# A change to a kernel

A Trainium2 kernel in Tile for eight cores. Each change is traced through the code before it is run; then its result is given, and at the end why.

## The inputs

From the reference program:

~~~python
kernel_name = 'mk_perceiver_d1_seqx_r4_036f2e'
~~~

The reference program's inputs, by name, type and shape, before any split over the cores:

~~~text
x: bfloat16 [1, 128, 512]
ctx_2048: bfloat16 [1, 12544, 512]
mask_BxSxS2_ff0: bfloat16 [1, 128, 12544]
L0_xattn_wq: bfloat16 [512, 512]
L0_xattn_bq: bfloat16 [512]
L0_xattn_wk: bfloat16 [512, 512]
L0_xattn_bk: bfloat16 [512]
L0_xattn_wv: bfloat16 [512, 512]
L0_xattn_bv: bfloat16 [512]
L0_xattn_wo: bfloat16 [512, 512]
L0_xattn_bo: bfloat16 [512]
L0_attn_Wq: bfloat16 [512, 256]
L0_attn_Wk: bfloat16 [512, 256]
L0_attn_Wkg1: bfloat16 [512, 16]
L0_attn_Wkg2: bfloat16 [16, 256]
L0_attn_bkg2: bfloat16 [256]
L0_attn_Wv: bfloat16 [512, 512]
L0_attn_Wg: bfloat16 [512, 512]
L0_attn_bg: bfloat16 [512]
L0_attn_Wo: bfloat16 [512, 512]
L0_ffn_gate_w: bfloat16 [16, 512]
L0_ffn_wg: bfloat16 [16, 512, 256]
L0_ffn_wu: bfloat16 [16, 512, 256]
L0_ffn_wd: bfloat16 [16, 256, 512]
~~~

## The kernel

This version passes the check below.

~~~python
from contextlib import ExitStack
import concourse.bass as bass
import concourse.tile as tile
from concourse import mybir
F32 = mybir.dt.float32
BF16 = mybir.dt.bfloat16
ALU = mybir.AluOpType
ACTF = mybir.ActivationFunctionType
AX = mybir.AxisListType
ENG = mybir.EngineType
MAGIC = 12582912.0
SHIFT = 40.0
NK = 1568
NT = 13
KT = [(i * 128, 128) for i in range(12)] + [(1536, 32)]
LEAD = 4
GROUPS = [list(range(8))]
A8 = ("core_a", "core_b", "hbm")
SET_EXPLN = "natural_log_exp_and_others"
SET_TANH = "exp_and_others"
def input_shard_spec():
    return {
        "ctx_2048": (None, A8, None),
        "mask_BxSxS2_ff0": (None, None, A8),
        "L0_attn_Wq": (None, A8),
        "L0_attn_Wk": (None, A8),
        "L0_attn_Wv": (None, A8),
        "L0_attn_Wg": (None, A8),
        "L0_attn_Wkg2": (None, A8),
        "L0_attn_bkg2": (A8,),
        "L0_attn_bg": (A8,),
        "L0_attn_Wo": (A8, None),
        "L0_ffn_wg": (A8, None, None),
        "L0_ffn_wu": (A8, None, None),
        "L0_ffn_wd": (A8, None, None),
    }
def kernel(tc: tile.TileContext, ins: dict, outs: list) -> None:
    nc = tc.nc
    V, S, P, G = nc.vector, nc.scalar, nc.tensor, nc.gpsimd
    SY = nc.sync
    out = outs[0]
    pid = nc.partition_id()
    with ExitStack() as es:
        const = es.enter_context(tc.sbuf_pool(name="const", bufs=1))
        tmp = es.enter_context(tc.sbuf_pool(name="tmp", bufs=2))
        wk_ps = es.enter_context(tc.psum_pool(name="wkps", bufs=2))
        ats = ExitStack()
        s_pool = ats.enter_context(tc.psum_pool(name="sps", bufs=1))
        o_pool = ats.enter_context(tc.psum_pool(name="ops", bufs=1))
        es.enter_context(tc.manual_schedule(engines={ENG.PE, ENG.DVE, ENG.Activation, ENG.Pool, ENG.SP}))
        def ct(shape, dt, name):
            return const.tile(shape, dt, name=name)
        rot = {"i": 0, "wide": True}
        def ps(shape, dt):
            if rot["wide"]:
                rot["i"] += 1
                k = rot["i"] % 8
                if k < 4:
                    return s_pool.tile(shape, dt, name="pt", tag=f"s{k}")
                if k < 6:
                    return o_pool.tile(shape, dt, name="pt", tag=f"o{k - 4}")
            return wk_ps.tile(shape, dt, name="pt", tag="w")
        x_bf = ct([128, 512], BF16, "x_bf")
        wn = {nm: ct([128, 4, 512], BF16, nm + "_n") for nm in ("wq", "wo")}
        wT = {nm: ct([128, 4, 512], BF16, "T_" + nm) for nm in ("wq", "wk", "wv", "wo")}
        ctx = ins["ctx_2048"][0]
        mask = ins["mask_BxSxS2_ff0"][0]
        mkT = ct([128, 12, 128], BF16, "mkT")
        m_tail = ct([128, 32], BF16, "m_tail")
        brow = ct([8, 128], BF16, "brow")
        cparts = []
        def load_w(eng, nm):
            eng.dma_start(wn[nm][:], ins["L0_xattn_" + nm].rearrange("(a p) c -> p a c", p=128))
        def load_ctxT(a, b):
            t = ct([128, 4, b - a], BF16, f"ctxT{a}")
            SY.dma_start_transpose(t[:], ctx[a:b, :])
            cparts.append((a, b, t))
        def cT(k0, n):
            for a, b, t in cparts:
                if a <= k0 < b:
                    return t[:, :, k0 - a : k0 - a + n]
        SY.dma_start_transpose(wT["wk"][:], ins["L0_xattn_wk"][:, :])
        S.dma_start(brow[0:4], ins["L0_xattn_bq"].rearrange("(a p) -> a p", p=128))
        S.dma_start(brow[4:8], ins["L0_xattn_bk"].rearrange("(a p) -> a p", p=128))
        S.dma_start(x_bf[:], ins["x"][0])
        S.preload_act_table_set(SET_EXPLN)
        load_ctxT(0, 128)
        load_ctxT(128, 512)
        load_w(SY, "wq")
        SY.dma_start_transpose(wT["wv"][:], ins["L0_xattn_wv"][:, :])
        SY.dma_start_transpose(mkT[:], mask[:, 0:1536])
        load_ctxT(512, 1024)
        load_ctxT(1024, NK)
        SY.dma_start(m_tail[:], mask[:, 1536:NK])
        load_w(SY, "wo")
        bvo = ct([1, 2, 512], BF16, "bvo")
        SY.dma_start(bvo[:, 0, :], ins["L0_xattn_bv"][:].unsqueeze(0))
        SY.dma_start(bvo[:, 1, :], ins["L0_xattn_bo"][:].unsqueeze(0))
        gqk = ct([128, 4, 2, 32], BF16, "gqk")
        SY.dma_start(gqk[:, :, 0, :], ins["L0_attn_Wq"].rearrange("(a p) c -> p a c", p=128))
        SY.dma_start(gqk[:, :, 1, :], ins["L0_attn_Wk"].rearrange("(a p) c -> p a c", p=128))
        gvg = ct([128, 4, 2, 64], BF16, "gvg")
        SY.dma_start(gvg[:, :, 0, :], ins["L0_attn_Wv"].rearrange("(a p) c -> p a c", p=128))
        SY.dma_start(gvg[:, :, 1, :], ins["L0_attn_Wg"].rearrange("(a p) c -> p a c", p=128))
        wkg1 = ct([128, 4, 16], BF16, "wkg1")
        SY.dma_start(wkg1[:], ins["L0_attn_Wkg1"].rearrange("(a p) c -> p a c", p=128))
        wkg2 = ct([16, 32], BF16, "wkg2")
        SY.dma_start(wkg2[:], ins["L0_attn_Wkg2"][:, :])
        bkg2 = ct([32, 1], BF16, "bkg2")
        SY.dma_start(bkg2[:], ins["L0_attn_bkg2"].rearrange("(p a) -> p a", a=1), allow_slow_non_contiguous=True)
        bg_c = ct([64, 1], BF16, "bg_c")
        SY.dma_start(bg_c[:], ins["L0_attn_bg"].rearrange("(p a) -> p a", a=1), allow_slow_non_contiguous=True)
        gwo = ct([64, 512], BF16, "gwo")
        SY.dma_start(gwo[:], ins["L0_attn_Wo"][:, :])
        gate_n = ct([16, 512], BF16, "gate_n")
        SY.dma_start(gate_n[:], ins["L0_ffn_gate_w"][:, :])
        ewg = ct([128, 2, 4, 256], BF16, "ewg")
        ewu = ct([128, 2, 4, 256], BF16, "ewu")
        ewd = ct([128, 2, 2, 512], BF16, "ewd")
        for e in range(2):
            SY.dma_start(ewg[:, e], ins["L0_ffn_wg"][e].rearrange("(a p) i -> p a i", p=128))
            SY.dma_start(ewu[:, e], ins["L0_ffn_wu"][e].rearrange("(a p) i -> p a i", p=128))
            SY.dma_start(ewd[:, e], ins["L0_ffn_wd"][e].rearrange("(a p) h -> p a h", p=128))
        ident = ct([128, 128], BF16, "ident")
        G.memset(ident[:], 1.0)
        G.affine_select(out=ident[:], in_=ident[:], compare_op=ALU.is_equal, fill=0.0, base=0, pattern=[[-1, 128]], channel_multiplier=1)
        identf = ct([128, 128], F32, "identf")
        G.tensor_copy(identf[:], ident[:])
        Vt = ct([128, 13, 16, 33], BF16, "Vt")
        G.memset(Vt[:, :, :, 32:33], 1.0)
        triu = ct([128, 128], BF16, "triu")
        G.memset(triu[:], 1.0)
        G.affine_select(out=triu[:], in_=triu[:], compare_op=ALU.is_ge, fill=0.0, base=0, pattern=[[1, 128]], channel_multiplier=-1)
        def ln_stats(src, n):
            st = tmp.tile([n, 6], F32, name="lnst", tag="lnst")
            V.bn_stats(st[:], src)
            mv = tmp.tile([n, 2], F32, name="lnmv", tag="lnmv")
            V.bn_aggr(mv[:], st[:])
            rs = tmp.tile([n, 1], F32, name="lnrs", tag="lnrs")
            S.activation(rs[:], mv[:, 1:2], ACTF.Ln, bias=1e-5)
            S.activation(rs[:], rs[:], ACTF.Exp, scale=-0.5)
            return mv, rs
        def absmax(dst, src):
            V.tensor_reduce(out=dst, in_=src, axis=AX.X, op=ALU.max, apply_absolute_value=True)
        def scale_inv(s, inv):
            V.tensor_scalar(s, s, 1.0 / 127.0, 1e-8, ALU.mult, ALU.max)
            V.reciprocal(inv, s)
        def quant2(dst, t, eng=None):
            (eng or V).tensor_scalar(dst, t, MAGIC, 127.0, ALU.subtract, ALU.min)
        def evac_clip(dst, src):
            V.tensor_scalar(dst, src, -127.0, None, ALU.max)
        def transpose_w(wnat, wT, kc, ev):
            pt = ps([128, 4, 128], BF16)
            for a in range(4):
                P.transpose(pt[:, a, :], wnat[:, a, kc * 128 : (kc + 1) * 128], ident[:])
            ev(wT[:, kc, :].rearrange("p (a q) -> p a q", a=4), pt[:])
        KTt = ct([128, 4, NK], BF16, "KTt")
        em = ct([128, 13, 128], BF16, "em")
        bcol = ct([128, 8], F32, "bcol")
        def stage_em(g):
            if g < 3:
                S.activation(em[:, 4 * g : 4 * g + 4, :], mkT[:, 4 * g : 4 * g + 4, :], ACTF.Exp)
            else:
                pm = ps([32, 128], BF16)
                P.transpose(pm[:], m_tail[:], ident[:])
                S.activation(em[:32, 12, :], pm[:], ACTF.Exp)
        def mm_K(t):
            k0, n = KT[t]
            pt = ps([128, 4, 128], F32)
            for g in range(4):
                for kc in range(4):
                    P.matmul(pt[:, g, :n], wT["wk"][:, kc, g * 128 : (g + 1) * 128], cT(k0, n)[:, kc, :], start=(kc == 0), stop=(kc == 3))
            return pt
        def ev_K(t, pt, eng=None):
            k0, n = KT[t]
            if eng is S:
                for g in range(4):
                    S.activation(KTt[:, g, k0 : k0 + n], pt[:, g, :n], ACTF.Identity, bias=bcol[:, 4 + g : 5 + g])
                return
            V.tensor_tensor(KTt[:, :, k0 : k0 + n], pt[:, :, :n], bcol[:, 4:8].unsqueeze(2).to_broadcast([128, 4, n]), ALU.add)
        def mm_V(t):
            k0, n = KT[t]
            pt = ps([128, 16, 32], F32)
            for kc in range(4):
                P.matmul(pt[:n].rearrange("p h d -> p (h d)"), cT(k0, n)[:, kc, :], wT["wv"][:, kc, :], start=(kc == 0), stop=(kc == 3))
            return pt
        def ev_V(t, pt, eng=None):
            k0, n = KT[t]
            if eng is S:
                S.copy(Vt[:n, t, :, 0:32], pt[:n])
            else:
                V.tensor_copy(Vt[:n, t, :, 0:32], pt[:n])
        pt = ps([128, 128], F32)
        for _ in range(44):
            P.matmul(pt[:], ident[:], ident[:], start=True, stop=True)
        sw_q = ct([128, 4], F32, "sw_q")
        iw_q = ct([128, 4], F32, "iw_q")
        wqt = ct([128, 4, 512], F32, "wqt")
        wqz = ct([128, 4, 512], BF16, "wqz")
        xqT = ct([128, 4, 128], BF16, "xqT")
        sxb = ct([128, 128], F32, "sxb")
        xn = ct([128, 512], F32, "xn")
        xq = ct([128, 512], BF16, "xq")
        sx = ct([128, 1], F32, "sx")
        ix = ct([128, 1], F32, "ix")
        def wq_scale(a):
            S.activation(wqt[:, a, :], wn["wq"][:, a, :], ACTF.Copy, scale=iw_q[:, a : a + 1], bias=MAGIC)
        pK0 = mm_K(0)
        pt = ps([128, 8], BF16)
        P.transpose(pt[:], brow[:], ident[:8, :8])
        mv, rs = ln_stats(x_bf[:], 128)
        V.tensor_copy(bcol[:], pt[:])
        V.tensor_scalar(xn[:], x_bf[:], mv[:, 0:1], rs[:], ALU.subtract, ALU.mult)
        absmax(sx[:], xn[:])
        scale_inv(sx[:], ix[:])
        ev_K(0, pK0, S)
        V.tensor_scalar(xn[:], xn[:], ix[:], MAGIC, ALU.mult, ALU.add)
        quant2(xq[:], xn[:])
        for a in range(2):
            absmax(sw_q[:, a : a + 1], wn["wq"][:, a, :])
        scale_inv(sw_q[:, 0:2], iw_q[:, 0:2])
        ev_K(1, mm_K(1), S)
        ev_K(2, mm_K(2), S)
        wq_scale(0)
        wq_scale(1)
        for a in range(2, 4):
            absmax(sw_q[:, a : a + 1], wn["wq"][:, a, :])
        scale_inv(sw_q[:, 2:4], iw_q[:, 2:4])
        G.tensor_scalar(wqt[:, 2, :], wn["wq"][:, 2, :], iw_q[:, 2:3], MAGIC, ALU.mult, ALU.add)
        V.tensor_scalar(wqt[:, 3, :], wn["wq"][:, 3, :], iw_q[:, 3:4], MAGIC, ALU.mult, ALU.add)
        for a in (0, 1, 3, 2):
            quant2(wqz[:, a, :], wqt[:, a, :])
        pK3 = mm_K(3)
        pt = ps([128, 4, 128], BF16)
        for a in range(4):
            P.transpose(pt[:, a, :], xq[:, a * 128 : (a + 1) * 128], ident[:])
        evac_clip(xqT[:], pt[:])
        pt = ps([128, 128], F32)
        P.matmul(pt[:], sx[:].to_broadcast([128, 128]), identf[:], start=True, stop=True)
        V.tensor_copy(sxb[:], pt[:])
        ev_K(3, pK3, S)
        ev_V(0, mm_V(0), S)
        ev_V(1, mm_V(1), S)
        ev_V(2, mm_V(2), S)
        for kc in range(4):
            transpose_w(wqz, wT["wq"], kc, evac_clip)
        pV3 = mm_V(3)
        ev_V(3, pV3, S)
        stage_em(0)
        pq = ps([128, 4, 128], F32)
        for g in range(4):
            for kc in range(4):
                P.matmul(pq[:, g, :], wT["wq"][:, kc, g * 128 : (g + 1) * 128], xqT[:, kc, :], start=(kc == 0), stop=(kc == 3))
        qf = ct([128, 4, 128], F32, "qf")
        QT = ct([128, 4, 128], BF16, "QT")
        for g in range(4):
            V.scalar_tensor_tensor(qf[:, g, :], pq[:, g, :], sw_q[:, g : g + 1], sxb[:], ALU.mult, ALU.mult)
            S.activation(QT[:, g, :], qf[:, g, :], ACTF.Identity, bias=bcol[:, g : g + 1])
        pK4 = mm_K(4)
        ev_K(4, pK4)
        rot["wide"] = False
        scale = float(1.0 / (32.0 ** 0.5))
        o_ps = [o_pool.tile([128, 264], F32, name=f"o_ps{i}", tag=f"o{i}") for i in range(2)]
        prs = [ct([128, 4, 4, 128], BF16, f"pr{i}") for i in range(2)]
        def stage_PV(t):
            k0, n = KT[t]
            pr = prs[t % 2]
            for j in range(4):
                for g in range(4):
                    h = 4 * g + j
                    P.matmul(
                        o_ps[h // 8][:, (h % 8) * 33 : (h % 8) * 33 + 33],
                        pr[:n, j, g, :],
                        Vt[:n, t, h, :],
                        start=(t == 0 and j == 0 and g % 2 == 0),
                        stop=(t == NT - 1),
                        skip_group_check=True,
                    )
        sw_o = ct([128, 4], F32, "sw_o")
        iw_o = ct([128, 4], F32, "iw_o")
        woz = ct([128, 4, 512], BF16, "woz")
        def wo_abs(a):
            absmax(sw_o[:, a : a + 1], wn["wo"][:, a, :])
        def wo_q(a):
            G.tensor_scalar(wqt[:, a, :], wn["wo"][:, a, :], iw_o[:, a : a + 1], MAGIC, ALU.mult, ALU.add)
            quant2(woz[:, a, :], wqt[:, a, :])
            V.tensor_scalar(woz[:, a, :], woz[:, a, :], -127.0, None, ALU.max)
            SY.dma_start_transpose(wT["wo"][:, :, a * 128 : (a + 1) * 128], woz[:, a, :])
        swoq = ct([128, 128], F32, "swoq")
        xbq = ct([128, 128], F32, "xbq")
        bvq = ct([128, 128], F32, "bvq")
        ones_r = ct([1, 32], BF16, "ones_r")
        G.memset(ones_r[:], 1.0)
        sel32 = ct([128, 32], BF16, "sel32")
        selp = ct([128, 32], BF16, "selp")
        a16 = ct([128, 32], F32, "a16")
        amat = ct([128, 128], F32, "amat")
        mask4 = ct([128, 4], F32, "mask4")
        qsel = ct([128, 4, 16], F32, "qsel")
        def fill_const():
            with nc.allow_low_precision(reason="0/1 selection"):
                V.tensor_reduce(out=sel32[:, 0:16], in_=ident[:].rearrange("p (r t) -> p t r", t=16), axis=AX.X, op=ALU.add)
            V.tensor_copy(sel32[:, 16:32], sel32[:, 0:16])
            for i in range(2):
                V.tensor_copy(selp[:, 16 * i : 16 * i + 16], ident[:, bass.ds(pid * 16, 16)])
            V.tensor_reduce(out=a16[:], in_=identf[:].rearrange("p (g u) -> p u g", u=32), axis=AX.X, op=ALU.add)
            V.tensor_reduce(out=mask4[:], in_=identf[:].rearrange("p (g u) -> p g u", u=32), axis=AX.X, op=ALU.add)
            V.tensor_tensor(qsel[:], a16[:, 0:16].unsqueeze(1).to_broadcast([128, 4, 16]), mask4[:].unsqueeze(2).to_broadcast([128, 4, 16]), ALU.mult)
            V.tensor_copy(amat[:].rearrange("p (b t) -> p b t", t=16), a16[:, 0:16].unsqueeze(1).to_broadcast([128, 8, 16]))
        def fill_xb():
            pt = ps([128, 2, 128], F32)
            for g in range(4):
                q = slice(32 * g, 32 * g + 32)
                P.matmul(pt[q, 0, :], ones_r[:], bvo[:, 0, g * 128 : (g + 1) * 128], start=True, stop=True, tile_position=(0, 32 * g))
                P.matmul(pt[q, 1, :], ones_r[:], bvo[:, 1, g * 128 : (g + 1) * 128], start=True, stop=False, tile_position=(0, 32 * g))
                P.matmul(pt[q, 1, :], selp[:], x_bf[:, g * 128 : (g + 1) * 128], start=False, stop=True, tile_position=(0, 32 * g))
            V.tensor_copy(bvq[:], pt[:, 0, :])
            V.tensor_copy(xbq[:], pt[:, 1, :])
        gateT = ct([128, 4, 16], BF16, "gateT")
        wkg = ct([128, 4, 32], BF16, "wkg")
        wkg1T = ct([16, 512], BF16, "wkg1T")
        def fill_misc1():
            pt = ps([128, 128], F32)
            for g in range(4):
                P.matmul(pt[32 * g : 32 * g + 32, :], sw_o[:, g : g + 1].to_broadcast([128, 32]), identf[:], start=True, stop=True, tile_position=(0, 32 * g))
            V.tensor_copy(swoq[:], pt[:])
        def fill_misc2():
            pt = ps([128, 4, 16], BF16)
            for a in range(4):
                P.transpose(pt[:, a, :], gate_n[:, a * 128 : (a + 1) * 128], ident[:16, :16])
            S.copy(gateT[:], pt[:])
        def fill_misc4():
            pt = ps([16, 4, 128], BF16)
            for a in range(4):
                P.transpose(pt[:, a, :], wkg1[:, a, :], ident[:])
            S.copy(wkg1T[:], pt[:].rearrange("p a c -> p (a c)"))
        def fill_misc3():
            pt = ps([128, 4, 32], F32)
            for a in range(4):
                P.matmul(pt[:, a, :], wkg1T[:, a * 128 : (a + 1) * 128], wkg2[:], start=True, stop=True)
            S.copy(wkg[:], pt[:])
        bkc = ct([32, 1], F32, "bkc")
        bgc = ct([64, 1], F32, "bgc")
        ones64 = ct([64, 1], F32, "ones64")
        G.memset(ones64[:], 1.0)
        mvv = ct([128, 4], F32, "mvv")
        def fill_small():
            V.tensor_copy(bkc[:], bkg2[:])
            V.tensor_copy(bgc[:], bg_c[:])
            V.tensor_reduce(out=mvv[:], in_=gvg[:, :, 0, :], axis=AX.X, op=ALU.add)
            V.tensor_scalar(mvv[:], mvv[:], 1.0 / 64, None, ALU.mult)
            V.tensor_tensor(gvg[:, :, 0, :], gvg[:, :, 0, :], mvv[:].unsqueeze(2).to_broadcast([128, 4, 64]), ALU.subtract)
        fillers = {
            0: fill_const,
            1: fill_xb,
            2: lambda: wo_abs(0),
            3: lambda: wo_abs(1),
            4: lambda: wo_abs(2),
            5: lambda: (wo_abs(3), scale_inv(sw_o[:], iw_o[:])),
            6: lambda: (wo_q(0), wo_q(1)),
            7: lambda: (wo_q(2), wo_q(3), fill_misc1()),
            8: fill_misc2,
            10: fill_misc4,
            11: fill_misc3,
            9: fill_small,
        }
        pieces = []
        def add_tile(u):
            k0, n = KT[u]
            box = {}
            def piece_K(g):
                if g == 0:
                    box["K"] = ps([128, 4, 128], F32)
                for kc in range(4):
                    P.matmul(box["K"][:, g, :n], wT["wk"][:, kc, g * 128 : (g + 1) * 128], cT(k0, n)[:, kc, :], start=(kc == 0), stop=(kc == 3))
                if g == 3:
                    return lambda: ev_K(u, box["K"])
            def piece_V(kc):
                if kc == 0:
                    box["V"] = ps([128, 16, 32], F32)
                P.matmul(box["V"][:n].rearrange("p h d -> p (h d)"), cT(k0, n)[:, kc, :], wT["wv"][:, kc, :], start=(kc == 0), stop=(kc == 3))
                if kc == 3:
                    ev_V(u, box["V"])
            pieces.extend([lambda g=g: piece_K(g) for g in range(4)] + [lambda k=k: piece_V(k) for k in range(4)])
        for u in range(LEAD, NT):
            add_tile(u)
        flat = pieces[4:]
        n_loop = NT - 1
        total = len(flat)
        for t in range(NT):
            k0, n = KT[t]
            pr = prs[t % 2]
            sps = [s_pool.tile([128, 4, 128], F32, name="pt", tag=f"s{j}") for j in range(4)]
            for g in range(4):
                for j in range(4):
                    P.matmul(sps[j][:n, g, :], KTt[32 * j : 32 * j + 32, g, k0 : k0 + n], QT[32 * j : 32 * j + 32, g, :], start=True, stop=True)
            def ex(j):
                S.activation(pr[:n, j], sps[j][:n], ACTF.Exp, bias=-SHIFT, scale=scale)
            def mul(j):
                (G if j == 0 else V).tensor_tensor(pr[:n, j], pr[:n, j], em[:n, t, :].unsqueeze(1).to_broadcast([n, 4, 128]), ALU.mult)
            cnt = (total * (t + 1)) // n_loop - (total * t) // n_loop if t < n_loop else 0
            done = {"i": 0}
            def run(upto):
                while done["i"] < cnt * upto // 4 and flat:
                    f = flat.pop(0)()
                    done["i"] += 1
                    if f:
                        f()
            ex(0)
            run(1)
            if t >= 1:
                stage_PV(t - 1)
            ex(1)
            mul(0)
            run(2)
            ex(2)
            mul(1)
            run(3)
            ex(3)
            mul(2)
            run(4)
            mul(3)
            if t % 4 == 0 and t // 4 + 1 < 4:
                stage_em(t // 4 + 1)
            if t in fillers:
                fillers[t]()
        stage_PV(NT - 1)
        o_sb = ct([128, 528], BF16, "o_sb")
        S.copy(o_sb[:, 0:264], o_ps[0][:])
        V.tensor_copy(o_sb[:, 264:528], o_ps[1][:])
        ats.close()
        tps = es.enter_context(tc.psum_pool(name="tps", bufs=6))
        def ps(shape, dt):
            return tps.tile(shape, dt, name="pt", tag="t")
        def a2a(dst, src):
            with tc.collective(replica_groups=GROUPS, shared_outs=[dst[:]], sems=1) as cc:
                inc = cc.remote_dma_broadcast_einops(dst[:], src[:], remote_sem=cc.sems[0], rearrange="R (S t) f -> S (R t) f", sizes={"S": 8})
                cc.wait_inc(cc.sems[0], inc, acquire=[dst[:]])
        def gather(dst, src):
            with tc.collective(replica_groups=GROUPS, shared_outs=[dst[:]], sems=1) as cc:
                inc = cc.remote_dma_broadcast_einops(dst[:], src[:], remote_sem=cc.sems[0], repeat="R p f -> S p R f")
                cc.wait_inc(cc.sems[0], inc, acquire=[dst[:]])
        wtile = wk_ps.tile([128, 128], F32, name="pt", tag="w")
        def warm(n):
            for _ in range(n):
                P.matmul(wtile[:], ident[:], ident[:], start=True, stop=True, skip_group_check=True)
        def quad_sum(rx, n):
            pt = ps([128, n], F32)
            for g in range(4):
                P.matmul(pt[32 * g : 32 * g + 32, :], sel32[:], rx[:, g * n : (g + 1) * n], start=True, stop=True, tile_position=(0, 32 * g))
            return pt
        o_rx = ct([128, 528], BF16, "o_rx")
        a2a(o_rx, o_sb)
        warm(14)
        po = quad_sum(o_rx, 132)
        warm(20)
        po = po[:].rearrange("p (h d) -> p h d", d=33)
        rl = ct([128, 4], F32, "rl")
        oo = ct([128, 128], F32, "oo")
        V.reciprocal(rl[:], po[:, :, 32])
        V.tensor_tensor(oo[:].rearrange("p (h d) -> p h d", d=32), po[:, :, 0:32], rl[:].unsqueeze(2).to_broadcast([128, 4, 32]), ALU.mult)
        V.tensor_tensor(oo[:], oo[:], bvq[:], ALU.add)
        so = ct([128, 1], F32, "so")
        io = ct([128, 1], F32, "io")
        so4 = ct([128, 4], F32, "so4")
        absmax(so[:], oo[:])
        V.tensor_scalar(so4[:], mask4[:], so[:], None, ALU.mult)
        pt = ps([128, 4], F32)
        P.matmul(pt[:], amat[:], so4[:], start=True, stop=True)
        warm(18)
        V.tensor_reduce(out=so[:], in_=pt[:], axis=AX.X, op=ALU.max)
        scale_inv(so[:], io[:])
        V.tensor_scalar(oo[:], oo[:], io[:], MAGIC, ALU.mult, ALU.add)
        oq = ct([128, 128], BF16, "oq")
        quant2(oq[:], oo[:])
        oqT = ct([128, 128], BF16, "oqT")
        pt = ps([128, 128], BF16)
        P.transpose(pt[:], oq[:], ident[:])
        evac_clip(oqT[:], pt[:])
        warm(4)
        pt = ps([128, 128], F32)
        for kc in range(4):
            for g in range(4):
                P.matmul(pt[32 * g : 32 * g + 32, :], oqT[:, 32 * kc : 32 * kc + 32], wT["wo"][:, kc, g * 128 : (g + 1) * 128], start=(kc == 0), stop=(kc == 3), tile_position=(0, 32 * g), skip_group_check=True)
        x1 = ct([128, 128], F32, "x1")
        V.scalar_tensor_tensor(x1[:], pt[:], so[:], swoq[:], ALU.mult, ALU.mult)
        V.tensor_tensor(x1[:], x1[:], xbq[:], ALU.add)
        def ln_gather(src, nm):
            st = ct([128, 6], F32, nm + "st")
            V.bn_stats(st[:], src[:])
            st4 = ct([128, 4, 6], F32, nm + "st4")
            warm(14)
            V.tensor_tensor(st4[:], mask4[:].unsqueeze(2).to_broadcast([128, 4, 6]), st[:].unsqueeze(1).to_broadcast([128, 4, 6]), ALU.mult)
            pt = ps([128, 24], F32)
            P.matmul(pt[:], amat[:], st4[:].rearrange("p g s -> p (g s)"), start=True, stop=True)
            mv = ct([128, 2], F32, nm + "mv")
            V.bn_aggr(mv[:], pt[:])
            rs = ct([128, 1], F32, nm + "rs")
            S.activation(rs[:], mv[:, 1:2], ACTF.Ln, bias=1e-5)
            S.activation(rs[:], rs[:], ACTF.Exp, scale=-0.5)
            nrm = ct([128, 128], BF16, nm + "n")
            warm(14)
            V.tensor_scalar(nrm[:], src[:], mv[:, 0:1], rs[:], ALU.subtract, ALU.mult)
            pt = ps([128, 4, 32], BF16)
            P.transpose(pt[:].rearrange("p g u -> p (g u)"), nrm[:], ident[:])
            if nm == "n2":
                S.preload_act_table_set(SET_TANH)
            snd = ct([128, 64], BF16, nm + "s")
            V.tensor_copy(snd[:].rearrange("p (g t) -> p g t", t=16), pt[:, :, 0:16])
            warm(18)
            rcv = ct([128, 8, 64], BF16, nm + "r")
            gather(rcv, snd)
            return rcv[:].rearrange("p r (g t) -> p g r t", g=4)
        nT = ln_gather(x1, "n1")
        pz = ps([32, 128], F32)
        for kc in range(4):
            P.matmul(pz[:], wkg[:, kc, :], nT[:, kc], start=(kc == 0), stop=(kc == 3))
        pg = ps([64, 128], F32)
        pv = ps([64, 128], F32)
        pqk = ps([32, 2, 128], F32)
        for dst, w, i in ((pg, gvg, 1), (pqk, gqk, 1), (pqk, gqk, 0), (pv, gvg, 0)):
            for kc in range(4):
                P.matmul(dst[:, i, :] if dst is pqk else dst[:], w[:, kc, i, :], nT[:, kc], start=(kc == 0), stop=(kc == 3))
        az = ct([32, 128], F32, "az")
        zm = ct([32, 128], F32, "zm")
        gg = ct([64, 128], F32, "gg")
        sg = ct([64, 128], F32, "sg")
        S.activation(az[:], pz[:], ACTF.Abs, bias=bkc[:])
        V.tensor_scalar(zm[:], pz[:], bkc[:], 0.0, ALU.add, ALU.min)
        V.tensor_scalar(gg[:], pg[:], bgc[:], None, ALU.add)
        S.activation(az[:], az[:], ACTF.Exp, scale=-1.0)
        S.activation(az[:], az[:], ACTF.Ln, bias=1.0)
        S.activation(sg[:], gg[:], ACTF.Exp, scale=-1.0)
        gkc = ct([32, 128], F32, "gkc")
        V.tensor_tensor_scan(gkc[:], zm[:], az[:], 0.0, ALU.add, ALU.subtract)
        ep = ct([32, 128], F32, "ep")
        en = ct([32, 128], F32, "en")
        S.activation(en[:], gkc[:], ACTF.Exp, scale=-1.0 / 16)
        V.tensor_scalar(sg[:], sg[:], 3e38, None, ALU.min)
        S.activation(ep[:], gkc[:], ACTF.Exp, scale=1.0 / 16)
        qd = ct([32, 128], BF16, "qd")
        kd = ct([32, 128], BF16, "kd")
        V.scalar_tensor_tensor(kd[:], pqk[:, 1, :], 0.125, en[:], ALU.mult, ALU.mult)
        S.activation(sg[:], sg[:], ACTF.Ln, bias=1.0)
        V.tensor_tensor(qd[:], pqk[:, 0, :], ep[:], ALU.mult)
        S.activation(sg[:], sg[:], ACTF.Exp, scale=-1.0)
        vT = ct([64, 128], BF16, "vT")
        V.tensor_copy(vT[:], pv[:])
        pt = ps([128, 64], BF16)
        P.transpose(pt[:], vT[:], ident[:64, :64])
        vv = ct([128, 64], BF16, "vv")
        S.copy(vv[:], pt[:])
        warm(2)
        pa = ps([128, 128], F32)
        P.matmul(pa[:], kd[:], qd[:], start=True, stop=True)
        AT = ct([128, 128], BF16, "AT")
        V.tensor_tensor(AT[:], pa[:], triu[:], ALU.mult)
        V.tensor_tensor(sg[:], sg[:], gg[:], ALU.mult)
        warm(5)
        pot = ps([64, 128], F32)
        P.matmul(pot[:], vv[:], AT[:], start=True, stop=True)
        pot2 = ps([64, 128], F32)
        P.matmul(pot2[:], vv[:], AT[:], start=True, stop=True)
        ogT = ct([64, 128], BF16, "ogT")
        V.tensor_tensor(ogT[:], pot[:], sg[:], ALU.mult)
        sq = ct([64, 128], F32, "sq")
        va = ct([128, 1], F32, "va")
        S.activation(sq[:], pot2[:], ACTF.Square)
        warm(4)
        px = [ps([128, 256], F32) for _ in range(2)]
        pvar = ps([128, 1], F32)
        P.matmul(pvar[:], sq[:], ones64[:], start=True, stop=True)
        for i in range(2):
            P.matmul(px[i][:], ogT[:], gwo[:, i * 256 : (i + 1) * 256], start=True, stop=True)
        S.activation(va[:], pvar[:], ACTF.Ln, bias=1e-5, scale=1.0 / 64)
        S.activation(va[:], va[:], ACTF.Exp, scale=-0.5)
        g_sb = ct([128, 512], BF16, "g_sb")
        S.activation(g_sb[:, 0:256], px[0][:], ACTF.Copy, scale=va[:])
        V.tensor_scalar(g_sb[:, 256:512], px[1][:], va[:], None, ALU.mult)
        g_rx = ct([128, 512], BF16, "g_rx")
        a2a(g_rx, g_sb)
        warm(24)
        pt = quad_sum(g_rx, 128)
        x2 = ct([128, 128], F32, "x2")
        V.tensor_tensor(x2[:], pt[:], x1[:], ALU.add)
        mT = ln_gather(x2, "n2")
        pgu = []
        for e in range(2):
            row = []
            for wt in (ewg, ewu):
                pp = ps([128, 2, 128], F32)
                for hf in range(2):
                    for kc in range(4):
                        P.matmul(pp[:, hf, :], wt[:, e, kc, hf * 128 : (hf + 1) * 128], mT[:, kc], start=(kc == 0), stop=(kc == 3))
                row.append(pp)
            pgu.append(row)
        plg = ps([16, 128], F32)
        for kc in range(4):
            P.matmul(plg[:], gateT[:, kc, :], mT[:, kc], start=(kc == 0), stop=(kc == 3))
        th = ct([128, 2, 2, 128], F32, "th")
        aT = ct([128, 2, 2, 128], BF16, "aT")
        lgT = ct([16, 128], F32, "lgT")
        py = [ps([128, 512], F32) for _ in range(2)]
        for e in range(2):
            S.activation(th[:, e], pgu[e][0][:], ACTF.Tanh, scale=0.5)
            V.scalar_tensor_tensor(th[:, e], th[:, e], 1.0, pgu[e][0][:], ALU.add, ALU.mult)
            V.scalar_tensor_tensor(aT[:, e], th[:, e], 0.5, pgu[e][1][:], ALU.mult, ALU.mult)
            if e == 0:
                S.copy(lgT[:], plg[:])
                plg2 = ps([128, 16], F32)
                P.transpose(plg2[:], lgT[:], identf[:16, :16])
            warm(3)
            for hf in range(2):
                P.matmul(py[e][:], aT[:, e, hf, :], ewd[:, e, hf, :], start=(hf == 0), stop=(hf == 1))
        lg = ct([128, 16], F32, "lg")
        V.tensor_copy(lg[:], plg2[:])
        m8 = ct([128, 8], F32, "m8")
        V.max(m8[:], lg[:])
        nm1 = ct([128, 1], F32, "nm1")
        V.tensor_scalar(nm1[:], m8[:, 0:1], -1.0, None, ALU.mult)
        exg = ct([128, 16], F32, "exg")
        zs = ct([128, 1], F32, "zs")
        S.activation(exg[:], lg[:], ACTF.Exp, bias=nm1[:], accum_out=zs[:])
        e2 = ct([128, 1], F32, "e2")
        S.activation(e2[:], m8[:, 1:2], ACTF.Exp, bias=nm1[:])
        den = ct([128, 1], F32, "den")
        V.scalar_tensor_tensor(den[:], zs[:], 1e-20, e2[:], ALU.mult, ALU.add)
        V.tensor_scalar(den[:], den[:], 1.0, None, ALU.add)
        V.reciprocal(den[:], den[:])
        cw = ct([128, 16], F32, "cw")
        V.scalar_tensor_tensor(cw[:], lg[:], m8[:, 1:2], exg[:], ALU.is_ge, ALU.mult)
        cw2 = ct([128, 2], F32, "cw2")
        V.tensor_scalar(cw2[:], cw[:, bass.ds(pid * 2, 2)], den[:], None, ALU.mult)
        y0 = ct([128, 512], F32, "y0")
        S.activation(y0[:], py[0][:], ACTF.Copy, scale=cw2[:, 0:1])
        y_sb = ct([128, 512], BF16, "y_sb")
        V.scalar_tensor_tensor(y_sb[:], py[1][:], cw2[:, 1:2], y0[:], ALU.mult, ALU.add)
        y_rx = ct([128, 512], BF16, "y_rx")
        pr = [ps([16, 256], F32) for _ in range(2)]
        for g in range(4):
            P.matmul(pr[g // 2][:, (g % 2) * 128 : (g % 2) * 128 + 128], qsel[:, g, :], x2[:], start=(g % 2 == 0), stop=False, skip_group_check=True)
        warm(8)
        a2a(y_rx, y_sb)
        for i in range(2):
            P.matmul(pr[i][:], sel32[:, 0:16], y_rx[:, i * 256 : (i + 1) * 256], start=False, stop=True, skip_group_check=True)
        r16 = ct([16, 512], BF16, "r16")
        S.copy(r16[:, 0:256], pr[0][:])
        V.tensor_copy(r16[:, 256:512], pr[1][:])
        res = ct([128, 512], BF16, "res")
        with tc.collective(replica_groups=GROUPS, shared_outs=[res[:]], sems=1) as cc:
            inc = cc.remote_dma_broadcast_einops(res[:], r16[:], remote_sem=cc.sems[0], repeat="R t f -> S (R t) f")
            cc.wait_inc(cc.sems[0], inc, acquire=[res[:]])
        SY.dma_start(out[0], res[:])
~~~

## The check

Each version is built for the chip and then run in the instruction-level simulator with its race detector on. The run must end, and the outputs must be finite and agree with the reference within bounds. A version can fail by a data race, a semaphore race, a deadlock, NaN or inf, wrong values, a read of memory that it has not written, or a refusal by the build. The simulator fills memory that was never written with NaN and refuses most reads of bytes that still belong to an earlier tile. Tile gives a tile its slot at its first write; tiles of one tag take their slots in the order in which the code first writes them, while other ready work may be reordered; a deadlock over slots is found when the kernel is built.

## Change 1, to the kernel above

~~~diff
--- before.py
+++ after.py
@@ -83,6 +83,9 @@
         S.dma_start(brow[0:4], ins["L0_xattn_bq"].rearrange("(a p) -> a p", p=128))
         S.dma_start(brow[4:8], ins["L0_xattn_bk"].rearrange("(a p) -> a p", p=128))
         S.dma_start(x_bf[:], ins["x"][0])
+        bvo = ct([1, 2, 512], BF16, "bvo")
+        S.dma_start(bvo[:, 0, :], ins["L0_xattn_bv"][:].unsqueeze(0))
+        S.dma_start(bvo[:, 1, :], ins["L0_xattn_bo"][:].unsqueeze(0))
         S.preload_act_table_set(SET_EXPLN)
         load_ctxT(0, 128)
         load_ctxT(128, 512)
@@ -93,9 +96,8 @@
         load_ctxT(1024, NK)
         SY.dma_start(m_tail[:], mask[:, 1536:NK])
         load_w(SY, "wo")
-        bvo = ct([1, 2, 512], BF16, "bvo")
-        SY.dma_start(bvo[:, 0, :], ins["L0_xattn_bv"][:].unsqueeze(0))
-        SY.dma_start(bvo[:, 1, :], ins["L0_xattn_bo"][:].unsqueeze(0))
+        bv_b = ct([128, 512], BF16, "bv_b")
+        SY.dma_start(bv_b[:], ins["L0_xattn_bv"][:].unsqueeze(0).to_broadcast([128, 512]))
         gqk = ct([128, 4, 2, 32], BF16, "gqk")
         SY.dma_start(gqk[:, :, 0, :], ins["L0_attn_Wq"].rearrange("(a p) c -> p a c", p=128))
         SY.dma_start(gqk[:, :, 1, :], ins["L0_attn_Wk"].rearrange("(a p) c -> p a c", p=128))
@@ -126,6 +128,8 @@
         G.affine_select(out=ident[:], in_=ident[:], compare_op=ALU.is_equal, fill=0.0, base=0, pattern=[[-1, 128]], channel_multiplier=1)
         identf = ct([128, 128], F32, "identf")
         G.tensor_copy(identf[:], ident[:])
+        ones_r = ct([1, 128], BF16, "ones_r")
+        G.memset(ones_r[:], 1.0)
         Vt = ct([128, 13, 16, 33], BF16, "Vt")
         G.memset(Vt[:, :, :, 32:33], 1.0)
         triu = ct([128, 128], BF16, "triu")
@@ -181,15 +185,16 @@
         def mm_V(t):
             k0, n = KT[t]
             pt = ps([128, 16, 32], F32)
+            P.matmul(pt[:n].rearrange("p h d -> p (h d)"), ones_r[:, :n], bvo[:, 0, :], start=True, stop=False)
             for kc in range(4):
-                P.matmul(pt[:n].rearrange("p h d -> p (h d)"), cT(k0, n)[:, kc, :], wT["wv"][:, kc, :], start=(kc == 0), stop=(kc == 3))
+                P.matmul(pt[:n].rearrange("p h d -> p (h d)"), cT(k0, n)[:, kc, :], wT["wv"][:, kc, :], start=False, stop=(kc == 3))
             return pt
         def ev_V(t, pt, eng=None):
             k0, n = KT[t]
             if eng is S:
                 S.copy(Vt[:n, t, :, 0:32], pt[:n])
             else:
-                V.tensor_copy(Vt[:n, t, :, 0:32], pt[:n])
+                V.tensor_tensor(Vt[:n, t, :, 0:32], pt[:n], bv_b[:n].rearrange("p (h d) -> p h d", d=32), ALU.add)
         pt = ps([128, 128], F32)
         for _ in range(44):
             P.matmul(pt[:], ident[:], ident[:], start=True, stop=True)
@@ -288,9 +293,6 @@
             SY.dma_start_transpose(wT["wo"][:, :, a * 128 : (a + 1) * 128], woz[:, a, :])
         swoq = ct([128, 128], F32, "swoq")
         xbq = ct([128, 128], F32, "xbq")
-        bvq = ct([128, 128], F32, "bvq")
-        ones_r = ct([1, 32], BF16, "ones_r")
-        G.memset(ones_r[:], 1.0)
         sel32 = ct([128, 32], BF16, "sel32")
         selp = ct([128, 32], BF16, "selp")
         a16 = ct([128, 32], F32, "a16")
@@ -308,14 +310,12 @@
             V.tensor_tensor(qsel[:], a16[:, 0:16].unsqueeze(1).to_broadcast([128, 4, 16]), mask4[:].unsqueeze(2).to_broadcast([128, 4, 16]), ALU.mult)
             V.tensor_copy(amat[:].rearrange("p (b t) -> p b t", t=16), a16[:, 0:16].unsqueeze(1).to_broadcast([128, 8, 16]))
         def fill_xb():
-            pt = ps([128, 2, 128], F32)
+            pt = ps([128, 128], F32)
             for g in range(4):
                 q = slice(32 * g, 32 * g + 32)
-                P.matmul(pt[q, 0, :], ones_r[:], bvo[:, 0, g * 128 : (g + 1) * 128], start=True, stop=True, tile_position=(0, 32 * g))
-                P.matmul(pt[q, 1, :], ones_r[:], bvo[:, 1, g * 128 : (g + 1) * 128], start=True, stop=False, tile_position=(0, 32 * g))
-                P.matmul(pt[q, 1, :], selp[:], x_bf[:, g * 128 : (g + 1) * 128], start=False, stop=True, tile_position=(0, 32 * g))
-            V.tensor_copy(bvq[:], pt[:, 0, :])
-            V.tensor_copy(xbq[:], pt[:, 1, :])
+                P.matmul(pt[q, :], ones_r[:, 0:32], bvo[:, 1, g * 128 : (g + 1) * 128], start=True, stop=False, tile_position=(0, 32 * g))
+                P.matmul(pt[q, :], selp[:], x_bf[:, g * 128 : (g + 1) * 128], start=False, stop=True, tile_position=(0, 32 * g))
+            V.tensor_copy(xbq[:], pt[:])
         gateT = ct([128, 4, 16], BF16, "gateT")
         wkg = ct([128, 4, 32], BF16, "wkg")
         wkg1T = ct([16, 512], BF16, "wkg1T")
@@ -424,6 +424,11 @@
                 stage_em(t // 4 + 1)
             if t in fillers:
                 fillers[t]()
+        wtile = wk_ps.tile([128, 128], F32, name="pt", tag="w")
+        def warm(n):
+            for _ in range(n):
+                P.matmul(wtile[:], ident[:], ident[:], start=True, stop=True, skip_group_check=True)
+        warm(30)
         stage_PV(NT - 1)
         o_sb = ct([128, 528], BF16, "o_sb")
         S.copy(o_sb[:, 0:264], o_ps[0][:])
@@ -440,10 +445,6 @@
             with tc.collective(replica_groups=GROUPS, shared_outs=[dst[:]], sems=1) as cc:
                 inc = cc.remote_dma_broadcast_einops(dst[:], src[:], remote_sem=cc.sems[0], repeat="R p f -> S p R f")
                 cc.wait_inc(cc.sems[0], inc, acquire=[dst[:]])
-        wtile = wk_ps.tile([128, 128], F32, name="pt", tag="w")
-        def warm(n):
-            for _ in range(n):
-                P.matmul(wtile[:], ident[:], ident[:], start=True, stop=True, skip_group_check=True)
         def quad_sum(rx, n):
             pt = ps([128, n], F32)
             for g in range(4):
@@ -451,28 +452,27 @@
             return pt
         o_rx = ct([128, 528], BF16, "o_rx")
         a2a(o_rx, o_sb)
-        warm(14)
+        warm(18)
         po = quad_sum(o_rx, 132)
-        warm(20)
+        warm(18)
         po = po[:].rearrange("p (h d) -> p h d", d=33)
         rl = ct([128, 4], F32, "rl")
         oo = ct([128, 128], F32, "oo")
         V.reciprocal(rl[:], po[:, :, 32])
         V.tensor_tensor(oo[:].rearrange("p (h d) -> p h d", d=32), po[:, :, 0:32], rl[:].unsqueeze(2).to_broadcast([128, 4, 32]), ALU.mult)
-        V.tensor_tensor(oo[:], oo[:], bvq[:], ALU.add)
         so = ct([128, 1], F32, "so")
         io = ct([128, 1], F32, "io")
-        so4 = ct([128, 4], F32, "so4")
         absmax(so[:], oo[:])
-        V.tensor_scalar(so4[:], mask4[:], so[:], None, ALU.mult)
         pt = ps([128, 4], F32)
-        P.matmul(pt[:], amat[:], so4[:], start=True, stop=True)
-        warm(18)
+        for g in range(4):
+            P.matmul(pt[:, g : g + 1], amat[32 * g : 32 * g + 32, :], so[32 * g : 32 * g + 32, :], start=True, stop=True)
+        warm(8)
         V.tensor_reduce(out=so[:], in_=pt[:], axis=AX.X, op=ALU.max)
         scale_inv(so[:], io[:])
         V.tensor_scalar(oo[:], oo[:], io[:], MAGIC, ALU.mult, ALU.add)
         oq = ct([128, 128], BF16, "oq")
         quant2(oq[:], oo[:])
+        warm(8)
         oqT = ct([128, 128], BF16, "oqT")
         pt = ps([128, 128], BF16)
         P.transpose(pt[:], oq[:], ident[:])
@@ -488,11 +488,10 @@
         def ln_gather(src, nm):
             st = ct([128, 6], F32, nm + "st")
             V.bn_stats(st[:], src[:])
-            st4 = ct([128, 4, 6], F32, nm + "st4")
-            warm(14)
-            V.tensor_tensor(st4[:], mask4[:].unsqueeze(2).to_broadcast([128, 4, 6]), st[:].unsqueeze(1).to_broadcast([128, 4, 6]), ALU.mult)
+            warm(8)
             pt = ps([128, 24], F32)
-            P.matmul(pt[:], amat[:], st4[:].rearrange("p g s -> p (g s)"), start=True, stop=True)
+            for g in range(4):
+                P.matmul(pt[:, 6 * g : 6 * g + 6], amat[32 * g : 32 * g + 32, :], st[32 * g : 32 * g + 32, :], start=True, stop=True)
             mv = ct([128, 2], F32, nm + "mv")
             V.bn_aggr(mv[:], pt[:])
             rs = ct([128, 1], F32, nm + "rs")
@@ -546,6 +545,7 @@
         S.activation(sg[:], sg[:], ACTF.Exp, scale=-1.0)
         vT = ct([64, 128], BF16, "vT")
         V.tensor_copy(vT[:], pv[:])
+        warm(16)
         pt = ps([128, 64], BF16)
         P.transpose(pt[:], vT[:], ident[:64, :64])
         vv = ct([128, 64], BF16, "vv")
@@ -554,8 +554,8 @@
         pa = ps([128, 128], F32)
         P.matmul(pa[:], kd[:], qd[:], start=True, stop=True)
         AT = ct([128, 128], BF16, "AT")
+        V.tensor_tensor(sg[:], sg[:], gg[:], ALU.mult)
         V.tensor_tensor(AT[:], pa[:], triu[:], ALU.mult)
-        V.tensor_tensor(sg[:], sg[:], gg[:], ALU.mult)
         warm(5)
         pot = ps([64, 128], F32)
         P.matmul(pot[:], vv[:], AT[:], start=True, stop=True)
@@ -579,58 +579,56 @@
         V.tensor_scalar(g_sb[:, 256:512], px[1][:], va[:], None, ALU.mult)
         g_rx = ct([128, 512], BF16, "g_rx")
         a2a(g_rx, g_sb)
-        warm(24)
+        warm(18)
         pt = quad_sum(g_rx, 128)
         x2 = ct([128, 128], F32, "x2")
         V.tensor_tensor(x2[:], pt[:], x1[:], ALU.add)
         mT = ln_gather(x2, "n2")
-        pgu = []
-        for e in range(2):
-            row = []
-            for wt in (ewg, ewu):
-                pp = ps([128, 2, 128], F32)
+        pgu = [[ps([128, 2, 128], F32) for _ in range(2)] for _ in range(2)]
+        def mm_gu(e):
+            for i, wt in enumerate((ewg, ewu)):
                 for hf in range(2):
                     for kc in range(4):
-                        P.matmul(pp[:, hf, :], wt[:, e, kc, hf * 128 : (hf + 1) * 128], mT[:, kc], start=(kc == 0), stop=(kc == 3))
-                row.append(pp)
-            pgu.append(row)
+                        P.matmul(pgu[e][i][:, hf, :], wt[:, e, kc, hf * 128 : (hf + 1) * 128], mT[:, kc], start=(kc == 0), stop=(kc == 3))
         plg = ps([16, 128], F32)
         for kc in range(4):
             P.matmul(plg[:], gateT[:, kc, :], mT[:, kc], start=(kc == 0), stop=(kc == 3))
+        lgT = ct([16, 128], F32, "lgT")
+        S.copy(lgT[:], plg[:])
+        mm_gu(0)
+        lg = wk_ps.tile([128, 16], F32, name="pt", tag="w")
+        P.transpose(lg[:], lgT[:], identf[:16, :16])
+        mm_gu(1)
         th = ct([128, 2, 2, 128], F32, "th")
         aT = ct([128, 2, 2, 128], BF16, "aT")
-        lgT = ct([16, 128], F32, "lgT")
+        m8 = ct([128, 8], F32, "m8")
+        nm1 = ct([128, 1], F32, "nm1")
+        exg = ct([128, 16], F32, "exg")
+        e12 = ct([128, 2], F32, "e12")
+        zs = ct([128, 1], F32, "zs")
+        den = ct([128, 1], F32, "den")
+        cw = ct([128, 16], F32, "cw")
+        cw2 = ct([128, 2], F32, "cw2")
+        S.activation(th[:, 0], pgu[0][0][:], ACTF.Tanh, scale=0.5)
+        V.max(m8[:], lg[:])
+        V.tensor_scalar(nm1[:], m8[:, 0:1], -1.0, None, ALU.mult)
+        V.scalar_tensor_tensor(th[:, 0], th[:, 0], 1.0, pgu[0][0][:], ALU.add, ALU.mult)
+        S.activation(exg[:], lg[:], ACTF.Exp, bias=nm1[:], accum_out=zs[:])
+        S.activation(e12[:], m8[:, 0:2], ACTF.Exp, bias=nm1[:], accum_out=den[:])
+        V.scalar_tensor_tensor(aT[:, 0], th[:, 0], 0.5, pgu[0][1][:], ALU.mult, ALU.mult)
         py = [ps([128, 512], F32) for _ in range(2)]
-        for e in range(2):
-            S.activation(th[:, e], pgu[e][0][:], ACTF.Tanh, scale=0.5)
-            V.scalar_tensor_tensor(th[:, e], th[:, e], 1.0, pgu[e][0][:], ALU.add, ALU.mult)
-            V.scalar_tensor_tensor(aT[:, e], th[:, e], 0.5, pgu[e][1][:], ALU.mult, ALU.mult)
-            if e == 0:
-                S.copy(lgT[:], plg[:])
-                plg2 = ps([128, 16], F32)
-                P.transpose(plg2[:], lgT[:], identf[:16, :16])
-            warm(3)
-            for hf in range(2):
-                P.matmul(py[e][:], aT[:, e, hf, :], ewd[:, e, hf, :], start=(hf == 0), stop=(hf == 1))
-        lg = ct([128, 16], F32, "lg")
-        V.tensor_copy(lg[:], plg2[:])
-        m8 = ct([128, 8], F32, "m8")
-        V.max(m8[:], lg[:])
-        nm1 = ct([128, 1], F32, "nm1")
-        V.tensor_scalar(nm1[:], m8[:, 0:1], -1.0, None, ALU.mult)
-        exg = ct([128, 16], F32, "exg")
-        zs = ct([128, 1], F32, "zs")
-        S.activation(exg[:], lg[:], ACTF.Exp, bias=nm1[:], accum_out=zs[:])
-        e2 = ct([128, 1], F32, "e2")
-        S.activation(e2[:], m8[:, 1:2], ACTF.Exp, bias=nm1[:])
-        den = ct([128, 1], F32, "den")
-        V.scalar_tensor_tensor(den[:], zs[:], 1e-20, e2[:], ALU.mult, ALU.add)
-        V.tensor_scalar(den[:], den[:], 1.0, None, ALU.add)
+        V.scalar_tensor_tensor(den[:], zs[:], 1e-20, den[:], ALU.mult, ALU.add)
+        V.scalar_tensor_tensor(cw[:], lg[:], m8[:, 1:2], exg[:], ALU.is_ge, ALU.mult)
         V.reciprocal(den[:], den[:])
-        cw = ct([128, 16], F32, "cw")
-        V.scalar_tensor_tensor(cw[:], lg[:], m8[:, 1:2], exg[:], ALU.is_ge, ALU.mult)
-        cw2 = ct([128, 2], F32, "cw2")
+        for hf in range(2):
+            P.matmul(py[0][:], aT[:, 0, hf, :], ewd[:, 0, hf, :], start=(hf == 0), stop=(hf == 1))
+        S.activation(th[:, 1], pgu[1][0][:], ACTF.Tanh, scale=0.5)
         V.tensor_scalar(cw2[:], cw[:, bass.ds(pid * 2, 2)], den[:], None, ALU.mult)
+        V.scalar_tensor_tensor(th[:, 1], th[:, 1], 1.0, pgu[1][0][:], ALU.add, ALU.mult)
+        V.scalar_tensor_tensor(aT[:, 1], th[:, 1], 0.5, pgu[1][1][:], ALU.mult, ALU.mult)
+        warm(3)
+        for hf in range(2):
+            P.matmul(py[1][:], aT[:, 1, hf, :], ewd[:, 1, hf, :], start=(hf == 0), stop=(hf == 1))
         y0 = ct([128, 512], F32, "y0")
         S.activation(y0[:], py[0][:], ACTF.Copy, scale=cw2[:, 0:1])
         y_sb = ct([128, 512], BF16, "y_sb")
~~~

### Trace

1. Hunks in order, without judgement.
- `bvo` and its two loads move from the SY queue to the S queue, ahead of `preload_act_table_set`.
- New `bv_b` [128, 512] BF16 is filled by a broadcast load on SY.
- `ones_r` grows from [1, 32] to [1, 128], and its memset moves up.
- `mm_V` opens its group with a K=1 bias matmul. The V branch of `ev_V` adds `bv_b`.
- `bvq` is removed. `fill_xb` uses one [128, 128] PSUM tile.
- `wtile` and `warm` move ahead of `stage_PV(NT - 1)`, with `warm(30)` added. Other warm counts change.
- The `oo` + `bvq` add is removed. `so4` is replaced by four 32-row matmuls into `pt[:, g : g + 1]`.
- In `ln_gather`, `st4` is replaced by four 32-row matmuls into `pt[:, 6 * g : 6 * g + 6]`.
- `warm(16)` is added before the `vT` transpose, and the `sg` and `AT` operations swap.
- The gate and expert tail is reordered. `lg` becomes a PSUM tile of tag "w", and `e12` with `accum_out=den[:]` replaces `e2`.

2. Is the V bias applied exactly once per tile? `mm_V` is called for t = 0, 1, 2, 3, each time with `S`. Its group starts with `ones_r[:, :n]` [1, 128] against `bvo[:, 0, :]` [1, 512], then kc 0..3 run with `start=False`, so the sum holds ctx·wv + bv, and `S.copy` adds nothing. Tiles 4..12 come from `add_tile`, where `piece_V` still starts at kc 0 without the bias, and `ev_V(u, box["V"])` has `eng=None`, so V adds `bv_b[:n]`. For tile 12, n = 32 and `bv_b[:32]` matches `pt[:32]`. Each tile gets the bias once. Column 32 of `Vt` stays 1, so (Σp(v+b))/Σp = Σpv/Σp + b, which is what `bvq` added. The operand is legal too: one PSUM input, one SBUF input, output in SBUF.

3. Are the new early reads written first? `ones_r` is memset by G before `mm_V` is traced, `bvo` is loaded on S, and `bv_b` is loaded before any `ev_V`. Tile makes the semaphores from those accesses. The broadcast is on the source side of the DMA, where repeats are harmless. `bvo` has no remaining line that uses it under an older definition.

4. `fill_xb`: for g = 0..3, `pt[32g:32g+32, :]` takes the `ones_r[:, 0:32]` matmul with start, then `selp` with stop. Each group lies in its own 32-partition quadrant, and a start clears bits only in quadrants it writes. The sums for bo plus x are kept; all 128 partitions are written before `V.tensor_copy(xbq[:], pt[:])`.

5. Can the moved `wtile` deadlock? Tag "w" has 2 slots. Its earlier tiles are the K, V and filler tiles, all evacuated by S or V operations traced before `warm(30)`. Those operations wait on earlier PE work only. `wtile` keeps one slot to the end and the next "w" tile is `lg`, which takes the other. `ats.close()` does not affect `wk_ps`. No cycle is found.

6. Now the maximum exchange:
`P.matmul(pt[:, g : g + 1], amat[32 * g : 32 * g + 32, :], so[32 * g : 32 * g + 32, :], start=True, stop=True)`.
Values first: `amat[p, m]` is 1 where p % 32 equals m % 16. For g = 0, column 0 of output row m is so[m % 16]; for g = 3 it is so[96 + m % 16]. The reduction over four columns then gives the maximum over quadrants, as `so4` did. A start clears bits over the bank, yet each group is a single matmul, so no partial sum is lost. Arithmetically it agrees.

7. Which part of the array and which bank does each of these use? The operands start at partitions 0, 32, 64, 96, with K = 32, so they run on row tiles (0,0), (32,0), (64,0), (96,0). The output of all four begins at partition 0 and spans 128 partitions in `pt`, a [128, 4] F32 tile of 16 bytes per partition: a single PSUM bank, all four quadrants. Does anything order the four writes? `so` is written by one `absmax`, so all four become ready together, and they are adjacent on PE with no other instruction between. The Trainium skill's PSUM page states that different row tiles may not access one bank at the same time, that software must synchronise them, and that hardware raises a collision or gives silently wrong sums at 1 to 2 columns. Its TensorE page says matmuls in distinct row groups run concurrently, starting about 4 ns apart. In-order start and completion therefore do not separate them. Tile gives two TensorE instructions queue order only, which does not suffice across row tiles.

8. Does the rest of the code show the same layout? In the attention loop, `sps[j][:n, g, :]` is written from rows 32j, and each j has its own tile of tag s{j}, hence its own bank. Successive matmuls over j never share a bank. The column-tiled cases, such as `quad_sum`, use all 128 rows and differ in column tile, with disjoint quadrants. The new code is the first to put different row tiles in one bank back to back.

9. `ln_gather` repeats it: `pt[:, 6 * g : 6 * g + 6]` with `st[32 * g : 32 * g + 32, :]`, for g = 0..3, a [128, 24] tile of 96 bytes, one bank. At 6 columns it lies in the range where the skill reports a raised error. This happens for n1 and again for n2. The old code used one 128-row matmul with a masked moving operand, which had no second row tile.

10. Tail slots, tag "t" with 6: first writes run `plg`, pgu00, pgu01, pgu10, pgu11, py0, py1, pr0, pr1. py1 needs one release, and `plg` is freed by `S.copy(lgT[:], plg[:])`. pr0 and pr1 need pgu00 and pgu01, freed by the V operations of expert 0. No operation freeing them waits on a later PE write. This closes.

11. Gate values: `e12` holds exp(m1−m1) and exp(m2−m1), and its accumulator is 1 + e2, so `den` = zs·1e-20 + 1 + e2, as before. `cw` reads `lg` from PSUM and `exg` from SBUF, one PSUM input. `exg` on S and `cw` on V share a bank, and Tile serialises different engines there. The `sg`/`AT` swap moves independent operations.

12. Weighing: bias, slots and gate values hold. The fault met first is the four row-tiled matmuls of the `so` exchange, adjacent, into one bank with nothing to separate them, followed by the same in both `ln_gather` calls. The forecast is a PSUM bank conflict. The remaining doubt is whether the checker treats same-engine row tiles as overlapping.

Verdict before the run: it fails with a data race (chance of passing: 21 in 100).

### Result

The version failed with a data race.

~~~text
concourse.bass_interp.WorkerRaceCondition: Worker process crashed during simulation: 1 (exit code 1), 2 (exit code 1), 3 (exit code 1), 4 (exit code 1), 5 (exit code 1), 6 (exit code 1), 7 (exit code 1), 8 (exit code 1)
Worker 1 raised bass_rust.PsumBankConflict: PSUM bank conflict (core 0): PE WRITE(pt_1431) and the earlier PE WRITE(pt_1431) both use PSUM bank 7, partitions 0-31, and nothing orders them: the earlier instruction is PE instruction #1710 and engine PE is only synchronized with PE instructions through #1673. PSUM collision: two Tensor Engine matmuls from different row tiles (stationary operands at SBUF partitions 0 and 32, tiling mode 32x128) write the same PSUM bank quadrant (partitions 0-127 and 0-127) without ordering. The PE array runs different row tiles of one tiling mode concurrently; on  [cut]
Prior Instruction I-1432 :  PE Matmult wait:S[DVE_88]>=122 out=[dt.float32@pt_1431_set:[[4, 128], [1, 1]]] in=[dt.float32@so_1428_set:[[1, 32], [1, 1]], dt.float32@amat_483_set:[[128, 32], [1, 128]]] start_tensor_calc=True stop_tensor_calc=True tile_size=(32, 128) tile_position=(0, 0)  layer=timed_kernel
Current Instruction I-1433 :  PE Matmult out=[dt.float32@pt_1431_set+1:[[4, 128], [1, 1]]] in=[dt.float32@so_1428_set+32:[[1, 32], [1, 1]], dt.float32@amat_483_set+4096:[[128, 32], [1, 128]]] start_tensor_calc=True stop_tensor_calc=True tile_size=(32, 128) tile_position=(32, 0)  layer=timed_kernel
Prior Instruction Traceback:
File "kernel.py", line 468, in kernel
P.matmul(pt[:, g : g + 1], amat[32 * g : 32 * g + 32, :], so[32 * g : 32 * g + 32, :], start=True, stop=True)
Current Instruction Traceback:
File "kernel.py", line 468, in tile_
~~~

## Trying a fix

Steps 7 and 9 hold. The message is step 7's case: I-1432 at tile_position (0, 0) and I-1433 at (32, 0) write `pt_1431` in bank 7 unordered. The repair must put all four matmuls on one full-height row tile, in `ln_gather` too.

~~~diff
--- before.py
+++ after.py
@@ -298,4 +298,5 @@
         a16 = ct([128, 32], F32, "a16")
         amat = ct([128, 128], F32, "amat")
+        amat4 = ct([128, 4, 128], F32, "amat4")
         mask4 = ct([128, 4], F32, "mask4")
         qsel = ct([128, 4, 16], F32, "qsel")
@@ -310,4 +311,5 @@
             V.tensor_tensor(qsel[:], a16[:, 0:16].unsqueeze(1).to_broadcast([128, 4, 16]), mask4[:].unsqueeze(2).to_broadcast([128, 4, 16]), ALU.mult)
             V.tensor_copy(amat[:].rearrange("p (b t) -> p b t", t=16), a16[:, 0:16].unsqueeze(1).to_broadcast([128, 8, 16]))
+            V.tensor_tensor(amat4[:], amat[:].unsqueeze(1).to_broadcast([128, 4, 128]), mask4[:].unsqueeze(2).to_broadcast([128, 4, 128]), ALU.mult)
         def fill_xb():
             pt = ps([128, 128], F32)
@@ -466,5 +468,5 @@
         pt = ps([128, 4], F32)
         for g in range(4):
-            P.matmul(pt[:, g : g + 1], amat[32 * g : 32 * g + 32, :], so[32 * g : 32 * g + 32, :], start=True, stop=True)
+            P.matmul(pt[:, g : g + 1], amat4[:, g, :], so[:], start=True, stop=True)
         warm(8)
         V.tensor_reduce(out=so[:], in_=pt[:], axis=AX.X, op=ALU.max)
@@ -492,5 +494,5 @@
             pt = ps([128, 24], F32)
             for g in range(4):
-                P.matmul(pt[:, 6 * g : 6 * g + 6], amat[32 * g : 32 * g + 32, :], st[32 * g : 32 * g + 32, :], start=True, stop=True)
+                P.matmul(pt[:, 6 * g : 6 * g + 6], amat4[:, g, :], st[:], start=True, stop=True)
             mv = ct([128, 2], F32, nm + "mv")
             V.bn_aggr(mv[:], pt[:])
~~~

Each of the four matmuls now has K = 128 and the same row tile, so queue order suffices. `amat4[:, g, :]` is zero outside quadrant g, so the columns keep their values, and `so4` and `st4` stay away. The new tile takes 2 KiB per partition, for which SBUF has room. A fault in the reordered tail or the moved `wtile`, hidden by the early stop, is the main risk; the slot counts appear to close. Chance of passing: 86 in 100.

The patched version passed the check.

The sentence "The repair must put all four matmuls on one full-height row tile" is too strict: a PSUM tile of its own for each row tile, as `sps[j]` has in the attention loop, would also keep them out of one bank. The passing run confirms that full-height matmuls remove the reported conflict and that none is reported in `ln_gather`, though neither matmul hunk was run alone; the patched version was not run on a chip. The patch cures the fault: all four matmuls contract 128 rows on one row tile, and queue order suffices. It keeps `so4` and `st4` out and gives up only the 32-row operands, at the price of `amat4` and one more Vector operation in `fill_const`.

## Why change 1 failed

The rule stands in the Trainium skill's PSUM page: different row tiles may not access one PSUM bank at the same time, and software has to order them. Before the change, one 128-row matmul over `so4` or `st4` did each exchange, so there was no second row tile.

A chip can be harmed (not run): that page measured silently wrong sums at 1 to 2 columns and error 1004 at 4 or more.

The trace in hindsight. The forecast was right, and steps 7 and 9 decided it: four adjacent 32-row matmuls into one bank, and queue order that does not cover row tiles.

Step 5 lists too little: "Its earlier tiles are the K, V and filler tiles". Tag "w" also holds the `xq` transposes (the seventh `ps` call, 7 % 8 = 7), the `transpose_w` tiles at kc 2 and 3 (calls 14 and 15) and `pm` from `stage_em(3)`. All are evacuated, by `evac_clip` or by `S.activation`. Its "wait on earlier PE work only" is too narrow as well, since `ev_V` also waits for the load of `bv_b`; none of these operations waits on later PE work, so its result stands.

Step 8 says that the column-tiled cases use all 128 rows. The `ones_r` matmuls of `fill_xb` contract one row only; they lie at row position 0 (`tile_position=(0, 32 * g)`), so its conclusion stands.

The result settles step 12's doubt about same-engine row tiles. The message names only the `so` exchange; step 9's place has the same layout, and the patched version no longer has it in either.

To carry over. When one masked 128-row matmul is split into matmuls on 32-partition slices of the operands, check that the differing row tiles do not write one PSUM bank quadrant without ordering, even where their columns are disjoint and each group is a single matmul.
